# A change to a kernel

A Trainium2 kernel in Tile. Each change is traced through the code before it is run; then its result is given, and at the end why.

## The inputs

From the reference program:

~~~python
kernel_name = 'mk_conv_preact_d1_conv_nchw256_8b64b0'
def setup_inputs(seed: int = 0):
    np.random.seed(seed)
    _w = jnp.asarray
    def _rec_inputs():
        import jax
        import jax.numpy as jnp
        _gk = jax.random.key(seed)
        x = 7.22e-05 + 1 * jax.random.normal(jax.random.fold_in(_gk, 1), (32, 256, 32, 32), jnp.float32)
        return x
    x = _rec_inputs()
    def _L0_conv_setup():
        import jax, jax.numpy as jnp
        import numpy as np
        N_HEADS = 8
        EMBED_C = 256
        OUT_C = 256
        MASK_CENTER = True
        def _to_multihead(t):
            B, C, S = t.shape
            return jnp.transpose(t.reshape(B, N_HEADS, C // N_HEADS, S), (0, 1, 3, 2))
        key = jax.random.key(seed)
        ks = jax.random.split(key, 5)
        B, C, H, W = (32, 256, 32, 32)
        x = jax.random.normal(ks[0], (B, C, H, W), dtype=jnp.float32)
        s = 1.0 / np.sqrt(C)
        q_w = jax.random.normal(ks[1], (EMBED_C, C), dtype=jnp.float32) * s
        q_b = jax.random.normal(ks[2], (EMBED_C,), dtype=jnp.float32) * s
        kv_w = jax.random.normal(ks[3], (EMBED_C + OUT_C, C), dtype=jnp.float32) * s
        kv_b = jax.random.normal(ks[4], (EMBED_C + OUT_C,), dtype=jnp.float32) * s
        return {'x': x, 'q_w': q_w, 'q_b': q_b, 'kv_w': kv_w, 'kv_b': kv_b}
    _L0_conv_all = _L0_conv_setup()
    _L0_conv_in = {k: v for k, v in _L0_conv_all.items() if k in ('q_w', 'q_b', 'kv_w', 'kv_b', )}
    del _L0_conv_all
    return {
        "x": x,
        "L0_conv_q_w": _L0_conv_in["q_w"],
        "L0_conv_q_b": _L0_conv_in["q_b"],
        "L0_conv_kv_w": _L0_conv_in["kv_w"],
        "L0_conv_kv_b": _L0_conv_in["kv_b"],
    }
~~~

## The kernel

This version passes the check below. Parts that the changes do not touch are left out, as marked.

~~~python
import math
from contextlib import ExitStack
import concourse.bass as bass
import concourse.tile as tile
from concourse import mybir
from concourse.masks import make_identity
from concourse._compat import with_exitstack
F32 = mybir.dt.float32
I32 = mybir.dt.int32
AF = mybir.ActivationFunctionType
ALU = mybir.AluOpType
AX = mybir.AxisListType
ENG = mybir.EngineType
PSUM = bass.MemoryType.PSUM
P = 128
HD = 32
CPG = 8
HALF = 512
MASKED = -10000.0
LOWEST = -1.0e30
# ... lines 21 to 23 left out
SHORT = 3 * P
ROW = 64
KEYS = 64
# ... lines 27 to 36 left out
):
    nc = tc.nc
    B, C, H, W = x.shape
    S = H * W
    NG = C // P
    NB = S // P
    NH = S // HALF
    BPH = HALF // P
    SCALE = 1.0 / math.sqrt(HD)
    const = ctx.enter_context(tc.tile_pool(name="const", bufs=1))
# ... lines 47 to 54 left out
    pick = const.tile([P, HD], F32, name="pick")
# ... lines 56 to 58 left out
    nc.gpsimd.affine_select(
        out=avg, in_=avg, pattern=[[-CPG, P // CPG], [0, CPG]],
        compare_op=ALU.is_ge, fill=0.0, base=0, channel_multiplier=1,
    )
    nc.gpsimd.affine_select(
        out=avg, in_=avg, pattern=[[CPG, P // CPG], [0, CPG]],
        compare_op=ALU.is_ge, fill=0.0, base=CPG - 1, channel_multiplier=-1,
# ... lines 66 to 69 left out
    inv_last = const.tile([P, 4, HALF // HD], F32, name="inv_last")
    place = const.tile([P, 1], mybir.dt.uint32, name="place")
    nc.gpsimd.iota(place, pattern=[[0, 1]], base=0, channel_multiplier=1)
# ... lines 73 to 76 left out
    wT = const.tile([P, NG, 3 * C], F32, name="wT")
    qk_bias = const.tile([P, 2, NG], F32, name="qk_bias")
    v_bias_col = const.tile([P, NG], F32, name="v_bias_col")
    def unshifted():
        live = {}
# ... lines 82 to 84 left out
        xpool = tc.alloc_tile_pool(name="xpool", bufs=4)
        def load_part(b, g, cols):
            if (g, cols.start) == (0, 0):
                live["x", b] = xpool.tile([P, NG, S], F32, tag="x", name=f"x_{b}")
            nc.sync.dma_start(out=live["x", b][:, g, cols], in_=x_in[b, :, g, cols])
        def load(b):
            width = S if b else HALF
            for g in range(NG):
                for at in range(0, S, width):
                    load_part(b, g, slice(at, at + width))
        load(0)
        work = tc.alloc_tile_pool(name="work", bufs=2)
        qkpool = tc.alloc_tile_pool(name="qkpool", bufs=2)
        epool = tc.alloc_tile_pool(name="epool", bufs=3)
        small = tc.alloc_tile_pool(name="small", bufs=2)
        dram = tc.alloc_tile_pool(name="dram", bufs=2, space=bass.MemoryType.DRAM)
        ps_s = tc.alloc_tile_pool(name="ps_s", bufs=2, space=PSUM)
        ps_t = tc.alloc_tile_pool(name="ps_t", bufs=1, space=PSUM)
        ps_o = tc.alloc_tile_pool(name="ps_o", bufs=1, space=PSUM)
        pools = [xpool, work, qkpool, epool, small, dram, ps_s, ps_t, ps_o]
        def lone(name):
            return ps_o.tile([P, HALF], F32, tag="acc", name=name)
        def room(name):
            at = live.pop("room", None)
            if at is None:
                at = ps_s.tile([P, 2, HALF], F32, tag="sT", name=name)
                live["room"] = at
                return at[:, 0, :]
            return at[:, 1, :]
        def load_weights(junk):
# ... lines 115 to 118 left out
            for n, w in enumerate((q_w, kv_w[0:C], kv_w[C : 2 * C])):
                live["wn", n] = epool.tile([P, 4, SHORT], F32, tag=f"eh{n}", bufs=1, name=f"wn_{n}")[:, :NG, :C]
                nc.sync.dma_start(out=live["wn", n], in_=w.rearrange("(o p) c -> p o c", p=P))
            nc.sync.dma_start(out=qk_bias[:, 0, :], in_=q_b.rearrange("(g p) -> p g", p=P))
            nc.sync.dma_start(out=qk_bias[:, 1, :], in_=kv_b[0:C].rearrange("(g p) -> p g", p=P))
            nc.sync.dma_start(out=v_bias_col, in_=kv_b[C : 2 * C].rearrange("(g p) -> p g", p=P))
        def turn_weights(n):
            wn = live["wn", n]
            pt = ps_s.tile([P, 2, HALF], F32, tag="sT", name=f"wt_{n}")
            for cc in range(NG):
                for o in range(NG):
                    nc.tensor.transpose(pt[:, cc, o * P : (o + 1) * P], wn[:, o, cc * P : (cc + 1) * P], ident)
            nc.scalar.copy(wT[:, :, n * C : (n + 1) * C], pt[:, :, :C])
        def keep_busy(n, width=P):
# ... lines 133 to 147 stand in the diff
        def norm_channels(b, g):
            if g == 0:
                live["mv", b] = small.tile([P, NG, 2], F32, tag="mv", name=f"mv_{b}")
                live["st", b] = small.tile([P, NG, NH * 6], F32, tag="st", bufs=1, name=f"st_{b}")
            st = live["st", b][:, g, :].rearrange("p (c s) -> p c s", c=NH)
            def one(c):
                nc.vector.bn_stats(st[:, c, :], live["x", b][:, g, c * HALF : (c + 1) * HALF])
            steps = [lambda c=c: one(c) for c in range(NH)]
            if b == 0:
                steps.append(lambda: nc.vector.bn_aggr(live["mv", b][:, g, :], st))
            return steps
# ... lines 159 to 170 left out
        def norm_groups(b):
# ... lines 172 to 174 left out
            return [lambda g=g: nc.vector.bn_aggr(mv[:, g, :], live["eight", b][:, :, g, :]) for g in range(NG)] + [
                lambda: nc.vector.tensor_scalar(mean, mv[:, :, 0], -1.0, None, ALU.mult),
                lambda: nc.vector.tensor_scalar(rstd, mv[:, :, 1], 1e-5, None, ALU.add),
            ]
        def norm_mean(b):
            mv = live["mv", b]
            pm = lone(f"pm_{b}")
            product(pm[:, :NG], avg, mv[:, :, 0])
            live["dev", b] = small.tile([P, NG], F32, tag="dev", bufs=1, name=f"dev_{b}")
# ... lines 184 to 191 left out
        def norm_variance(b):
            pv = lone(f"pv_{b}")
            product(pv[:, :NG], avg, live.pop(("dev", b)))
# ... lines 195 to 204 left out
        def norm_apply(b, hf, g, which=(0, 1)):
            if (g, which[0]) == (0, 0):
                live["xn", b, hf] = work.tile([P, NG, HALF], F32, tag="xn", bufs=2, name=f"xn_{b}_{hf}")
            xn, xt = live["xn", b, hf][:, g, :], live["x", b][:, g, hf * HALF : (hf + 1) * HALF]
            rstd = live["rstd", b][:, g : g + 1]
            for s in which:
                to, of = blocks(xn, s), blocks(xt, s, s == 1)
                if (b, hf, s) == (0, 0, 1):
                    nc.scalar.activation(to, live["less_mean"][:, g], AF.Identity, scale=rstd)
                elif b == 0:
                    nc.vector.tensor_scalar(to, of, live["minus_mean", b][:, g : g + 1], rstd, ALU.add, ALU.mult)
                else:
                    nc.scalar.activation(to, of, AF.Identity, bias=live["shift", b][:, g : g + 1], scale=rstd)
        def project_qk(b, g, n, hf, bank=room):
            key = ("qk"[n], b, g)
            if hf == 0:
                live[key] = qkpool.tile([P, S], F32, tag="qk"[n], name=f"{'qk'[n]}_{b}_{g}")
# ... lines 222 to 231 stand in the diff
            if (g, n, hf) == (1, 1, 0):
                nc.scalar.sem_inc(copied, 1)
        def project_v(b, n, bank=room):
# ... lines 235 to 246 stand in the diff
            def qk(n, g, hf, *bank):
                return lambda: project_qk(b, g, n, hf, *bank)
            def v(n, *bank):
                return lambda: project_v(b, n, *bank)
            early = [lone] if b == 0 else []
            return [
                qk(0, 0, 0, *early), qk(1, 0, 0), qk(0, 0, 1, *early), v(0, *early), qk(1, 0, 1), qk(0, 1, 0, lone),
# ... lines 254 to 279 stand in the diff
            order, waits = [], 0
            for word in VISITS[i][4].split():
                if word == "W":
                    order.append(waits)
# ... lines 284 to 290 stand in the diff
                if isinstance(op, int) or op[2] is None:
                    continue
                later = [
                    m for m in range(n + 1, len(order))
                    if not isinstance(order[m], int) and order[m][2] == op[2] and order[m][0] != op[0]
                ]
                if later:
                    met = [k for k in order[n : later[0]] if isinstance(k, int)]
                    raised[met[-1], op[:2]] = n
            begin = order.index(0)
            ends = {n: k for (k, _), n in raised.items()}
            for n, k in ends.items():
                order_of = [m for m, x in enumerate(order) if x == k and isinstance(x, int)]
# ... lines 304 to 337 stand in the diff
            banks = [ps_s.tile([P, 2, HALF], F32, tag="sT", name=f"sT_{name}_{a}") for a in range(2)]
            tri = ps_t.tile([P, 3 * HALF], F32, tag="tri", name=f"tri_{name}")
            long_of = {j: banks[a][:, n, :] for a in range(2) for n, j in enumerate(heads[a])}
            first, rest = [], []
            for n, op in enumerate(order):
                if isinstance(op, int):
                    live["free", op] = live.get(("free", op), 0) + list(ends.values()).count(op)
                    wait = nc.tensor.wait_ge(bank_free[op], live["free", op])
                    for ins in first:
                        tc.declare_no_dep(wait.ins, ins.ins, reason="the semaphore orders them")
# ... lines 348 to 351 left out
                if op[2] is not None:
                    if n < begin:
                        tc.no_tile_sem_insts.add(ins.ins.name)
                        first.append(ins)
                    else:
                        rest.append(ins)
            for lo in rest:
                for ins in first:
                    tc.declare_no_dep(lo.ins, ins.ins, reason="the semaphore orders them")
            for a in range(2):
                step = heads[a][1] - heads[a][0]
                nc.scalar.activation(e[:, heads[a][0] : heads[a][1] + 1 : step, :], banks[a], AF.Exp)
            if v == N - 3:
                nc.scalar.sem_inc(begun, 1)
            exp = nc.scalar.activation(
                eh[:, :, :wide], tri.rearrange("p (j q) -> p j q", q=SHORT)[:, :, :wide], AF.Exp
            )
            for ins in first:
                tc.add_to_no_dep_group(f"first_{name}", ins.ins)
                tc.add_to_no_dep_group("first", ins.ins)
            tc.declare_no_dep(exp.ins, group=f"first_{name}", reason="through the last products")
            tc.declare_fence(exp.ins, group=f"first_{name}")
            live["e", b, g, "L", i], live["e", b, g, "H", i] = e, eh
            mask(b, g, i)
        def tile_of(b, g, at):
            kind, i, cols = at
            return live["e", b, g, kind, i][:, :, cols]
        def values(b, v, part):
            g, i = divmod(v, len(VISITS))
            hf, *parts = PRODUCTS[i]
            total = sum(map(len, parts))
            for n, (at, kb, of) in enumerate(parts[part], part * len(parts[0])):
                first, last = FIRST[hf] == i and n == 0, LAST[hf] == i and n == total - 1
                if first:
                    live["acc"] = lone(f"acc_{b}_{g}_{hf}")
                acc, e = live["acc"], tile_of(b, g, at)
                for j in range(4):
                    h = 4 * g + j
                    nc.tensor.matmul(
                        acc[HD * j : HD * (j + 1), of], lhsT=live["v", b][:, kb, h * HD : (h + 1) * HD],
                        rhs=e[:, j, :], start=first, stop=last, skip_group_check=True,
                    )
            if part and LAST[hf] == i:
                if (b, g, hf) == (B - 1, NG - 1, NH - 1):
                    live["num", b, NH * g + hf] = acc
                else:
                    num = work.tile([P, HALF], F32, tag="num", bufs=8, name=f"num_{b}_{g}_{hf}")
                    nc.scalar.copy(num, acc)
                    live["num", b, NH * g + hf] = num
        def add_keys(b, v):
            g, i = divmod(v, len(VISITS))
            def one(to, at):
                to = tile_of(b, g, to)
                nc.vector.tensor_add(to, to, tile_of(b, g, at))
            hf = PRODUCTS[i][0]
            if LAST[hf] == i:
                live["sum", b, g, hf] = live["e", b, g, "L", hf]
            return [lambda pair=pair: one(*pair) for pair in ADDS[i]]
        def in_turn(chains):
            chains = [list(c) for c in chains]
            while any(chains):
# ... lines 413 to 415 left out
        def fold(b, n, rows):
            total = live["sum", b, *divmod(n, NH)]
            if (n, rows) == (1, HD):
                nc.gpsimd.drain()
            if (n, rows) == (1, 2 * HD):
                nc.gpsimd.wait_ge(begun, b + 1)
            if (n, rows) == (3, 2 * HD):
                nc.gpsimd.wait_ge(copied, b + 2)
            nc.gpsimd.dma_start(out=total[:rows], in_=total[rows : 2 * rows], accum_op=ALU.add)
        def stack(b, n):
            if n == 0:
                live["folded", b] = work.tile([P, 4, HALF], F32, tag="folded", bufs=1, name=f"folded_{b}")
            total = live.pop(("sum", b, *divmod(n, NH)))
            nc.sync.dma_start(out=live["folded", b][n * HD : (n + 1) * HD], in_=total[:HD])
        def sum_folded(b, heads):
            if heads.start == 0:
                live["rows", b] = small.tile([P, ROW], F32, tag="rows", name=f"rows_{b}")
            def turn(j):
                live["turned", j] = small.tile([P, HALF], F32, tag="turned", name=f"turned_{b}_{j}")
                nc.vector.transpose(live["turned", j], live["folded", b][:, j, :])
            def reduce(j):
                nc.vector.tensor_reduce(
                    live["rows", b][:, j * HALF // HD : (j + 1) * HALF // HD],
                    live.pop(("turned", j)).rearrange("p (k r) -> p k r", r=HD), AX.X, ALU.add,
                )
            return [lambda j=j, f=f: f(j) for f in (turn, reduce) for j in heads]
        def sum_keys(pd, e, of, start=True, stop=True):
            for j in range(4):
                nc.tensor.matmul(
                    pd[HD * j : HD * (j + 1), of], lhsT=pick, rhs=e[:, j, :],
                    start=start, stop=stop, skip_group_check=True,
                )
        def sums(n, parts, more=True):
# ... lines 449 to 451 left out
            for k, (at, of) in enumerate(parts):
                sum_keys(
                    live["pd", n], tile_of(B - 1, n // NH, at), of, start and k == 0, k == len(parts) - 1 and not more
# ... lines 455 to 457 left out
            elif not more:
                live["den", n] = small.tile([P, HALF], F32, tag="den", bufs=2, name=f"den_{n}")
                nc.scalar.copy(live["den", n], live["pd", n])
        def check(b):
            rows = live["rows", b]
            def both():
                nc.vector.scalar_tensor_tensor(in_range, rows, SUM_MIN, in_range, ALU.is_ge, ALU.mult)
                nc.vector.scalar_tensor_tensor(in_range, rows, SUM_MAX, in_range, ALU.is_le, ALU.mult)
            return [both]
        def invert(b, between=lambda: None):
            rows = live["rows", b]
# ... lines 469 to 471 left out
            nc.vector.reciprocal(inv, rows)
# ... lines 473 to 476 left out
            nc.sync.dma_start(
                out=spread.rearrange("a n j (m c) -> (n j m) a c", c=HD), in_=turned.rearrange("p (a c) -> p a c", a=2),
            )
        def with_scores(ahead=0):
            v = live["visit"]
            more = [n for i in range(v + 1, v + 1 + ahead) for n in PROGRAMS[i % len(VISITS)][1].values()]
            nc.sync.wait_ge(bank_free[0], live["free", 0] + more.count(0))
        def spread_inverses(b, h):
            if h == 0:
                live["rb", b] = work.tile([P, 4, HALF], F32, tag="rb", bufs=1, name=f"rb_{b}")
            nc.sync.dma_start(
                out=live["rb", b][h * HD : (h + 1) * HD],
                in_=live["spread", b][h // 2, :, h % 2, :].unsqueeze(0).broadcast_to([HD, 4, HALF]),
            )
        def invert_here(b, n, within=slice(0, HALF)):
            if ("rb", b) not in live:
                live["rb", b] = work.tile([P, 4, HALF], F32, tag="folded", bufs=1, name="rb_last")
            k = (within.stop - within.start) // HD
            turned = small.tile([P, HALF], F32, tag="turned", name=f"turned_{b}_{n}_{within.start}")[:, : k * HD]
            inv = inv_last[:, n, within.start // HD : within.stop // HD]
            return [
                lambda: nc.vector.transpose(turned, live["den", n][:, within]),
                lambda: nc.vector.reciprocal(inv, turned.rearrange("p (k r) -> p k r", r=HD)[:, :, 0]),
                lambda: nc.vector.transpose(
                    live["rb", b][:, n, within].rearrange("p (k r) -> p k r", r=HD),
                    inv.unsqueeze(2).broadcast_to([P, k, HD]),
                ),
            ]
        def finish(b, n, within=slice(0, HALF), later=None, queue=nc.sync):
            g, hf = divmod(n, NH)
# ... lines 507 to 519 stand in the diff
                if later is None:
# ... lines 521 to 530 stand in the diff
            last = inv_last.rearrange("p n k -> p (n k)")
            bounds = [small.tile([P, ROW], F32, tag=tag, name=f"{tag}_last") for tag in ("rows", "inv")]
            nc.gpsimd.tensor_scalar(bounds[0], last, 1.0 / SUM_MAX, None, ALU.is_ge)
            nc.gpsimd.tensor_scalar(bounds[1], last, 1.0 / SUM_MIN, None, ALU.is_le)
            pc = room("pc")
            for n, part in enumerate([in_range] + bounds):
                nc.tensor.matmul(pc[0:1, :ROW], lhsT=ones, rhs=part, start=n == 0, stop=n == 2)
            count = const.tile([1, 1], F32, name="count")
            nc.scalar.activation(pc[0:1, :ROW], pc[0:1, :ROW], AF.Identity, accum_out=count)
            inside = const.tile([1, 1], I32, name="inside")
            nc.scalar.copy(inside, count)
# ... lines 542 to 579 stand in the diff
        FIRST, LAST = (0, 2), (1, 4)
# ... lines 581 to 593 stand in the diff
                (("L", 1, Q(2, 4)), ("D", 3, Q(0, 2))),
# ... lines 595 to 605 stand in the diff
        def when(i, f, where=at):
            where.setdefault(i, []).append(f)
        def prepare(b, whens):
            for n, f in zip(whens, [
                lambda: norm_channels(b, 0), lambda: norm_channels(b, 1), lambda: norm_gather(b), lambda: norm_spread(b),
                lambda: norm_groups(b), lambda: norm_rstd(b),
            ] + [lambda hf=hf, g=g: norm_apply(b, hf, g) for hf, g in ((0, 0), (0, 1), (1, 0))]
              + [lambda s=s: norm_apply(b, 1, 1, (s,)) for s in range(2)]):
                if n is None:
                    in_turn([f() or []])
                elif isinstance(n, tuple):
                    n[1].setdefault(n[0], []).insert(len(beside.get(n[0], ())) if n[1] is beside else 0, f)
                else:
                    when(n, f, after)
        def between():
            for chain in live["chains"]:
                if chain:
                    chain.pop(0)()
                    return
        PROJECT = (-5, -4, -2, -3, 0, 1, 1, -1, 2, 4, 3, 6)
        PREPARE = (-13, -12, -10, -10, -9, -8, -7, -6, -4, -4, -3)
        SUMS = (4, 6, 8, 11)
        STACK = (6, 9, 11, 14)
        LOAD = 5
        SPREAD = (1, 1, 3, 4)
        FINISH = (N + 11, N + 11, N + 12, N + 13)
        every = range(4)
        ALIGN = 52, 0, 16
        with tc.manual_schedule(engines={ENG.PE, ENG.Activation, ENG.DVE, ENG.Pool, ENG.SP}):
            junk = small.tile([P, 1], F32, tag="most", name="junk")
            nc.scalar.activation(junk, ones, AF.Exp)
            load_weights(junk)
            for _ in range(ALIGN[0]):
                nc.vector.drain()
            for _ in range(ALIGN[1]):
                nc.gpsimd.wait_ge(live["arrived"], 1)
            keep_busy(56, HD)
# ... lines 643 to 645 left out
            keep_busy(6, HD)
            odd = work.tile([P, 4, HALF], F32, tag="folded", bufs=1, name="less_mean")[:, 0, :]
            live["less_mean"] = odd.rearrange("p (g n t) -> p g n t", g=NG, t=P)
            for g in range(NG):
                nc.scalar.activation(
                    live["less_mean"][:, g], blocks(live["x", 0][:, g, :HALF], 1, True), AF.Identity,
# ... lines 652 to 657 left out
            for _ in range(ALIGN[2]):
                nc.sync.drain()
            norm_deviation(0)
            norm_variance(0)
            turn_weights(0)
            norm_rstd(0)
            for hf in range(NH):
                for g in range(NG):
                    norm_apply(0, hf, g)
                if hf == 0:
                    turn_weights(1)
                    keep_busy(1)
                    turn_weights(2)
                    nc.vector.tensor_scalar_mul(qk_bias[:, 0, :], qk_bias[:, 0, :], SCALE)
            units = projections(0)
            for n, f in zip((None, None, 0, None, 0, 1, 1, 1) + PROJECT[8:], units):
                if n is None:
                    f()
                else:
                    when(n, f)
            if B > 1:
                prepare(1, (None, None, None, None, (1, beside), 2, 3, 4, 6, 6, 7))
            for b in range(B):
                first, last = b * N, b == B - 1
                if b >= 1:
                    for n, f in zip(PROJECT, projections(b)):
                        when(first + n, f)
                if b >= 2:
                    for n in range(NG * NH):
                        cols = slice(n % NH * HALF, (n % NH + 1) * HALF)
                        v = max(first - 2 * N + LOAD, 0)
                        if n % NH == 0:
                            when(v, lambda n=n: with_scores(n // NH))
                        when(v, lambda b=b, n=n, cols=cols: load_part(b, n // NH, cols))
                    prepare(b, [
                        (first + n, {5: at}.get(k, beside)) if k in (0, 1, 4, 5) else first + n for k, n in enumerate(PREPARE)
                    ])
                if not last:
                    for n in every:
                        v = first + SUMS[n]
                        when(v, lambda b=b, n=n: fold(b, n, 2 * HD), at if n == 0 else after)
                        when(v + 1, lambda b=b, n=n: fold(b, n, HD), after)
                        when(first + STACK[n], lambda b=b, n=n: stack(b, n), at if n else after)
                    late = b == B - 2
                    v = first + N + (4 if late else 5)
                    when(v, lambda b=b: sum_folded(b, every[:2]), beside)
                    when(v + 1, lambda b=b: sum_folded(b, every[2:]), beside)
# ... lines 705 to 710 left out
                    if not late:
                        when(first + FINISH[0], lambda b=b: check(b), beside)
                    for n in every:
                        v = first + (N + 8 + n // 2 if late else FINISH[n])
                        later = None if late else lambda send, first=first, v=v, n=n: when(*((first + 2 * N + 3, send) if n < 2 else (v + 1, send, after)))
                        when(v, lambda b=b, n=n, later=later: finish(b, n, later=later), beside)
                else:
                    when(first + 4, lambda: sums(0, WHOLE_OF[:1], False), after)
                    when(first + 7, lambda: sums(1, WHOLE_OF[1:2], False))
                    when(first + 8, lambda: sums(2, WHOLE_OF[2:3] + FIRST_ROWS, False))
                    for n, v in enumerate((6, 7, 8)):
                        when(first + v, lambda b=b, n=n: in_turn([invert_here(b, n)]), after)
                        when(first + v, lambda b=b, n=n: in_turn([finish(b, n)]), after)
            for i in range(B * N + 1):
                live["visit"] = i
                live.pop("room", None)
                if i < B * N:
                    scores(*divmod(i, N))
                b, v = divmod(i - 1, N)
                if i == B * N:
                    sums(3, FOURTH, False)
                live["chains"] = [f() for f in beside.pop(i, ())]
                if i:
                    values(b, v, 0)
                for f in at.pop(i, ()):
# ... lines 736 to 740 left out
                if i == B * N - 1:
                    sums(3, WHOLE_OF[3:] + SECOND + THIRD)
                for f in after.pop(i, ()):
                    f()
            assert not at and not after and not beside
# ... lines 746 to 748 left out
        for ins in nc.cur_bb.bb.instructions:
            if "TilePoolBoundary op=release" in ins.concise():
                tc.declare_no_dep(ins, group="first", reason="exponentials behind them are waited for")
        return inside
    def shifted():
        with ExitStack() as inner:
            pool = inner.enter_context(tc.tile_pool(name="g_pool", bufs=1))
            ps = inner.enter_context(tc.tile_pool(name="g_ps", bufs=1, space=PSUM))
            v_bias = pool.tile([P, C], F32, name="v_bias")
            nc.sync.dma_start(out=v_bias, in_=kv_b[C : 2 * C].rearrange("(o c) -> o c", o=1).broadcast_to([P, C]))
# ... lines 759 to 761 left out
            nc.gpsimd.iota(hidden_i, pattern=[[-P, NB]], base=S, channel_multiplier=-1)
# ... lines 763 to 766 left out
            nc.gpsimd.affine_select(
                out=mask, in_=mask, pattern=[[-1, 2 * S]],
                compare_op=ALU.is_gt, fill=LOWEST, base=S, channel_multiplier=1,
# ... lines 770 to 772 left out
            nc.gpsimd.affine_select(
                out=head_rows, in_=head_rows, pattern=[[-HD, 4]],
                compare_op=ALU.is_ge, fill=0.0, base=0, channel_multiplier=1,
            )
            nc.gpsimd.affine_select(
                out=head_rows, in_=head_rows, pattern=[[HD, 4]],
                compare_op=ALU.is_ge, fill=0.0, base=HD - 1, channel_multiplier=-1,
# ... lines 780 to 782 left out
            for j in range(4):
                nc.gpsimd.memset(head_cols[:, j * (P + HD) : j * (P + HD) + HD], 1.0)
            with tc.For_i(0, B, 1) as b:
                xt = pool.tile([P, NG, S], F32, name="g_x")
                nc.sync.dma_start(out=xt, in_=x_in[bass.ds(b, 1)].rearrange("o p g s -> p (o g) s"))
                mv = pool.tile([P, NG, 2], F32, name="g_mv")
                for g in range(NG):
                    st = pool.tile([P, NH, 6], F32, name="g_st")
                    for c in range(NH):
                        nc.vector.bn_stats(st[:, c, :], xt[:, g, c * HALF : (c + 1) * HALF])
                    nc.vector.bn_aggr(mv[:, g, :], st)
                pp = ps.tile([P, HALF], F32, name="g_pp")
                nc.tensor.matmul(pp[:, :NG], lhsT=avg, rhs=mv[:, :, 0], start=True, stop=True)
                mean = pool.tile([P, NG], F32, name="g_mean")
                nc.scalar.activation(mean, pp[:, :NG], AF.Identity, scale=-1.0)
                dev = pool.tile([P, NG], F32, name="g_dev")
                nc.gpsimd.tensor_tensor(dev, mv[:, :, 0], mean, ALU.add)
# ... lines 800 to 805 left out
                xn = pool.tile([P, NG, S], F32, name="g_xn")
# ... lines 807 to 821 left out
                with tc.For_i(0, NG, 1) as g:
                    qk = pool.tile([P, 2 * S], F32, name="g_qk")
                    for n in range(2):
                        nc.gpsimd.tensor_copy(still, wT[:, :, bass.ds(n * C + g * P, P)])
                        for hf in range(NH):
                            for cc in range(NG):
                                nc.tensor.matmul(
                                    pp, lhsT=still[:, cc, :], rhs=xn[:, cc, hf * HALF : (hf + 1) * HALF],
# ... lines 830 to 837 left out
                    with tc.For_i(0, NB, 1) as i, tc.For_i(0, 4, 1) as j:
# ... lines 839 to 873 left out
                        cols = bass.ds(g * S + i * P, P)
# ... lines 875 to 886 left out
def kernel(**inputs):
# ... lines 888 to 894 left out
    for name in _INS:
        a = _np.ascontiguousarray(inputs[name])
        arrays[f"in_{name}_dram"] = a
        args.append(nc.dram_tensor(f"in_{name}_dram", a.shape, _mybir.dt.from_np(a.dtype), kind="ExternalInput").ap())
    shape = inputs["x"].shape
    args.append(nc.dram_tensor("out_0_dram", shape, _mybir.dt.float32, kind="ExternalOutput").ap())
# ... lines 901 to 904 left out
~~~

## The check

Each version is built for the chip and then run in the instruction-level simulator with its race detector on. The run must end, and the outputs must be finite and agree with the reference within bounds. A version can fail by a data race, a semaphore race, a deadlock, NaN or inf, wrong values, a read of memory that it has not written, or a refusal by the build. The simulator fills memory that was never written with NaN and refuses most reads of bytes that still belong to an earlier tile. Tile gives a tile its slot at its first write; tiles of one tag take their slots in the order in which the code first writes them, while other ready work may be reordered; a deadlock over slots is found when the kernel is built.

## Change 1, to the kernel above

~~~diff
--- before.py
+++ after.py
@@ -133,15 +133,12 @@
             pt = ps_s.tile([P, 2, HALF], F32, tag="sT", name="busy")
             for _ in range(n):
                 nc.tensor.matmul(pt[:width, 0, :width], lhsT=ident[:, :width], rhs=ident[:, :width], start=True, stop=True)
-        def product(out, lhsT, rhs, start=True, stop=True, more=1):
+        def product(out, lhsT, rhs, start=True, stop=True):
             for c in range(P // HD):
-                part, n = slice(HD * c, HD * (c + 1)), more if c == 0 else 1
-                width = rhs.shape[-1] // n
-                for k in range(n):
-                    cols = slice(k * width, (k + 1) * width)
-                    nc.tensor.matmul(
-                        out[part, cols], lhsT=lhsT[:, part], rhs=rhs[:, cols], start=start, stop=stop, skip_group_check=True
-                    )
+                part = slice(HD * c, HD * (c + 1))
+                nc.tensor.matmul(
+                    out[part], lhsT=lhsT[:, part], rhs=rhs, start=start, stop=stop, skip_group_check=True
+                )
         def blocks(tokens, s, turned=False):
             of = tokens.rearrange("p (n t) -> p n t", t=P)[:, s::2, :]
             return of[:, :, ::-1] if turned else of
@@ -221,11 +218,12 @@
                 live[key] = qkpool.tile([P, S], F32, tag="qk"[n], name=f"{'qk'[n]}_{b}_{g}")
             cols = slice(hf * HALF, (hf + 1) * HALF)
             pp = bank(f"pp_{b}_{g}_{n}_{hf}")
-            for cc in range(NG):
-                product(
-                    pp, wT[:, cc, n * C + g * P : n * C + (g + 1) * P], live["xn", b, hf][:, cc, :],
-                    start=cc == 0, stop=cc == NG - 1, more=2 if (g, n, cc) == (0, 0, NG - 1) else 1,
-                )
+            for s in range(2):
+                for cc in range(NG):
+                    product(
+                        blocks(pp, s), wT[:, cc, n * C + g * P : n * C + (g + 1) * P],
+                        blocks(live["xn", b, hf][:, cc, :], s, n == 0 and s == 1), start=cc == 0, stop=cc == NG - 1,
+                    )
             nc.scalar.activation(
                 live[key][:, cols], pp, AF.Identity, bias=qk_bias[:, n, g : g + 1], scale=(SCALE, 1.0)[n],
             )
@@ -235,12 +233,12 @@
             if n == 0:
                 live["v", b] = work.tile([P, NB, C], F32, tag="v", name=f"v_{b}")
             pp = bank(f"ppv_{b}_{n}").rearrange("p (s c) -> p s c", c=C)
-            hf, at = divmod(2 * n * P, HALF)
+            hf, at = divmod(2 * n, BPH)
             for s in range(2):
-                tokens = slice(at + s * P, at + (s + 1) * P)
                 for cc in range(NG):
                     product(
-                        pp[:, s, :], live["xn", b, hf][:, cc, tokens], wT[:, cc, 2 * C : 3 * C], start=cc == 0, stop=cc == NG - 1,
+                        pp[:, s, :], live["xn", b, hf][:, cc, (at + s) * P : (at + s + 1) * P], wT[:, cc, 2 * C : 3 * C],
+                        start=cc == 0, stop=cc == NG - 1,
                     )
             nc.scalar.copy(live["v", b][:, 2 * n : 2 * n + 2, :], pp)
         def projections(b):
@@ -250,30 +248,40 @@
                 return lambda: project_v(b, n, *bank)
             early = [lone] if b == 0 else []
             return [
-                qk(0, 0, 0, *early), qk(1, 0, 0), qk(0, 0, 1, *early), v(0, *early), qk(1, 0, 1), qk(0, 1, 0, lone),
-                qk(1, 1, 0), v(1), v(2), v(3), qk(0, 1, 1), qk(1, 1, 1, lone),
+                qk(0, 0, 0, *early), qk(1, 0, 0), qk(0, 0, 1, *early), qk(1, 0, 1), v(0, lone), v(1, *early),
+                qk(0, 1, 0), qk(1, 1, 0), qk(0, 1, 1, lone), v(2), qk(1, 1, 1), v(3),
             ]
         def both(label, kb, first, width, at=0):
-            return [(label, c, at, kb, first, width) for c in (0, KEYS)]
-        def row(kb, blocks, more=()):
+            return [(label, c, [at], kb, first, width) for c in (0, KEYS)]
+        def pair(kb):
             return [
-                ("o", 0, 0, kb + 1, (kb + 1) * P, KEYS), ("o", KEYS, 0, kb + 1, (kb + 1) * P, P),
-                ("e", 0, KEYS, kb, kb * P, blocks * P),
-                ("e", KEYS, P, kb, kb * P + KEYS, blocks * P - KEYS),
-            ] + list(more)
+                ("e", 0, [0], kb, kb * P, 2 * P), ("e", KEYS, [KEYS], kb, kb * P + KEYS, 2 * P - KEYS),
+                ("o", 0, [2 * P], kb + 1, (kb + 1) * P + KEYS, KEYS), ("o", KEYS, [0, 2 * P], kb + 1, (kb + 1) * P, P),
+            ]
         def pieces(i):
             kb, first, short, _, _ = VISITS[i]
             ops = {}
             for j in range(4):
-                for label, c, at, k, q, width in short:
-                    at += j * SHORT
-                    while width:
-                        bank = at // HALF
-                        n = min(width, (bank + 1) * HALF - at)
-                        ops.setdefault((j, label, bank), []).append((j, c, bank, at, k, q, n))
-                        at, q, width = at + n, q + n, width - n
+                for label, c, places, k, q, width in short:
+                    width //= len(places)
+                    parts = {}
+                    for n, at in enumerate(places):
+                        at, of, left = at + j * SHORT, q + n * width, width
+                        while left:
+                            bank = at // HALF
+                            n = min(left, (bank + 1) * HALF - at)
+                            parts.setdefault(bank, []).append((at, of, n))
+                            at, of, left = at + n, of + n, left - n
+                    for bank, of in parts.items():
+                        step = of[-1][0] - of[0][0]
+                        ops.setdefault((j, label, bank), []).append(
+                            (j, c, bank, of[0][0], k, of[0][1], sum(n for _, _, n in of), step)
+                        )
                 for label, a, b in (("L", 0, HALF), ("La", 0, HALFBANK), ("Lb", HALFBANK, HALF)):
-                    ops[j, label, None] = [(j, c, None, a, kb, first + a, b - a) for c in (0, KEYS)]
+                    ops[j, label, None] = [(j, c, None, a, kb, first + a, b - a, 0) for c in (0, KEYS)]
+                if i == 0:
+                    ops[j, "L", None] = [(j, 0, None, 0, kb, first, HALF, 0), (j, KEYS, None, KEYS, kb, first + KEYS, HALF - KEYS, 0)]
+                    ops[j, "z", None] = [(j, KEYS, None, 0, BPH, BPH * P + KEYS, KEYS, 0)]
             return ops
         def program(i):
             named = pieces(i)
@@ -284,7 +292,7 @@
                     waits += 1
                 else:
                     j, label = int(word[0]), word[1:]
-                    key = (j, label, None) if label[0] == "L" else (j, label[:-1], int(label[-1]))
+                    key = (j, label, None) if label[0] in "Lz" else (j, label[:-1], int(label[-1]))
                     order += named[key]
             raised = {}
             for n, op in enumerate(order):
@@ -304,34 +312,44 @@
                 assert n < begin <= order_of[0]
             return order, ends, begin
         def score(b, g, to, op):
-            j, c, _, at, kb, first, width = op
+            j, c, _, at, kb, first, width, step = op
             rows = slice(HD * j, HD * (j + 1))
+            to, of = to[c : c + KEYS, at : at + max(width, step + width // 2)], live["q", b, g][rows, first : first + width]
+            if step:
+                to, of = [part.rearrange("p (a t) -> p a t", t=width // 2) for part in (to, of)]
+                to = to[:, :: 2 * step // width, :]
             return nc.tensor.matmul(
-                to[c : c + KEYS, at : at + width], lhsT=live["k", b, g][rows, kb * P + c : kb * P + c + KEYS],
-                rhs=live["q", b, g][rows, first : first + width], start=True, stop=True, skip_group_check=True,
+                to, lhsT=live["k", b, g][rows, kb * P + c : kb * P + c + KEYS], rhs=of, start=True, stop=True, skip_group_check=True
             )
-        def select(to, of, odd):
+        def select(to, of, odd=0, first=0):
             nc.gpsimd.affine_select(
-                out=to, in_=of, pattern=[[0, 4], [(1, -1)[odd], P]], compare_op=ALU.is_gt, fill=0.0, base=0,
-                channel_multiplier=(-1, 1)[odd],
+                out=to, in_=of, pattern=[[0, 4], [1, to.shape[-1]]], compare_op=ALU.is_gt, fill=0.0,
+                base=first - (P - 1 if odd else 0), channel_multiplier=1 if odd else -1,
             )
         def mask(b, g, i):
             e, eh = live["e", b, g, "L", i], live["e", b, g, "H", i]
             if i == 0:
-                select(e[:, :, :P], e[:, :, :P], 0)
+                corner = live["e", b, g, "C", i] = epool.tile([P, 4, P], F32, tag="c", bufs=1, name=f"corner_{b}_{g}")
+                select(corner[:, :, KEYS:], e[:, :, :KEYS], first=KEYS)
+                select(e[:, :, :P], e[:, :, :P])
                 nc.gpsimd.memset(e[0:1, :, 0:1], 1.0)
+                nc.gpsimd.tensor_copy(corner[:KEYS, :, KEYS:], eh[:KEYS, :, :KEYS])
+                select(eh[:, :, :P], eh[:, :, :P], 1)
+            elif i == 2:
+                select(live["e", b, g, "C", 0][:, :, :KEYS], eh[:, :, :KEYS])
                 select(eh[:, :, :P], eh[:, :, :P], 1)
             elif i < 4:
-                square = epool.tile([P, 4, 2 * P], F32, tag="d", bufs=3, name=f"diagonal_{b}_{g}_{i}")
+                square = epool.tile([P, 4, 2 * P], F32, tag="d", bufs=2, name=f"diagonal_{b}_{g}_{i}")
                 live["e", b, g, "D", i] = square
-                for s in range(2):
-                    select(square[:, :, s * P : (s + 1) * P], eh[:, :, (1 - s) * KEYS : (3 - s) * KEYS], s)
+                select(square[:, :, :P], eh[:, :, :P])
+                for n in (0, 1):
+                    select(square[:, :, P + n * KEYS : P + (n + 1) * KEYS], eh[:, :, 2 * n * P : 2 * n * P + KEYS], 1, n * KEYS)
         def scores(b, v):
             g, i = divmod(v, len(VISITS))
             name = f"{b}_{g}_{i}"
             _, _, short, sooner, _ = VISITS[i]
             order, ends, begin = PROGRAMS[i]
-            wide = max(at + width for _, _, at, _, _, width in short)
+            wide = max(at[-1] + width // len(at) for _, _, at, _, _, width in short)
             e = epool.tile([P, 4, HALF], F32, tag="e0" if i < 2 else "e", bufs=4 if i < 2 else 3, name=f"e_{name}")
             eh = epool.tile([P, 4, SHORT], F32, tag=f"eh{(b * N + v) % 3}", bufs=1, name=f"eh_{name}")
             heads = [sooner, [j for j in range(4) if j not in sooner]]
@@ -507,13 +525,8 @@
             cols = slice(hf * HALF + within.start, hf * HALF + within.stop)
             num, rb, xt = live["num", b, n], live["rb", b][:, n, within], live["x", b]
             num = num[:, within]
-            start, count = within.start // P, (within.stop - within.start) // P
-            def add(s):
-                nc.vector.scalar_tensor_tensor(
-                    blocks(rb, s), blocks(num, s, (start + s) % 2 == 1), v_bias_col[:, g : g + 1],
-                    blocks(xt[:, g, cols], s), ALU.add, ALU.add,
-                )
             def end():
+                nc.vector.scalar_tensor_tensor(rb, num, v_bias_col[:, g : g + 1], xt[:, g, cols], ALU.add, ALU.add)
                 if cols.start == 0:
                     nc.vector.tensor_copy(rb[:, 0:1], xt[:, g, 0:1])
                 send = lambda: queue.dma_start(out=x_out[b, :, g, cols], in_=rb)
@@ -521,10 +534,7 @@
                     send()
                 else:
                     later(send)
-            parts = min(count, 2)
-            return [lambda: nc.vector.tensor_mul(num, num, rb)] + [lambda s=s: add(s) for s in range(parts - 1)] + [
-                lambda: (add(parts - 1), end())
-            ]
+            return [lambda: nc.vector.tensor_mul(num, num, rb), end]
         def end_last(b):
             both = [slice(0, HALF - P), slice(HALF - P, HALF)]
             in_turn([invert_here(b, 3, part) for part in both])
@@ -542,38 +552,36 @@
             in_turn([finish(b, 3, part, queue=nc.sync if part.start == 0 else nc.scalar) for part in both])
             return inside
         Q = lambda a, b: slice(int(a * P), int(b * P))
-        WHOLE = "1s0 2s1 3s2 0L 2L 1L 3L W 0s0 1s1 W 2s2"
         VISITS = [
-            (0, 0, both("s", 1, P, 3 * P), (0, 2), WHOLE),
-            (0, HALF, row(2, 2), (2, 3), "2e2 1e1 3La 0e0 0o0 3Lb 2L 1L 0L W 3e2 3o2 2e1 W 1o0 2o1 1e0"),
             (
-                1, HALF, row(4, 1, both("x", 5, 6 * P, P + KEYS, P + KEYS)), (2, 3),
-                "1e1 2x2 0x0 3Lb 0o0 1x1 2Lb 0e0 3La 1Lb 2La W 0Lb 3o2 1La 3x2 W 2o1 0La 2e1 1o0 3e2 1e0 2x1",
+                0, 0, [
+                    ("y", 0, [0], 4, 4 * P + KEYS, KEYS), ("s", 0, [KEYS], 1, P + KEYS, 3 * P - KEYS),
+                    ("s", KEYS, [0], 1, P, 3 * P),
+                ], (2, 3), "2s2 0z 1s1 0y0 3L 0s0 2L 1z 1L 3z 2z 0L W 3s2 2s1 2y1 W 1s0 3y2 1y0",
             ),
+            (0, HALF, pair(2), (2, 3), "1o1 2o2 3La 0o0 1e1 0e0 2L 1L 3Lb 0L W 3o2 2e1 3e2 W 1o0 1e0 2o1"),
             (
-                2, HALF, row(6, 2, both("x", 5, 7 * P + KEYS, KEYS, 2 * P + KEYS)), (0, 1),
-                "3x2 1o0 2o1 0Lb 1e0 2e1 3e2 1Lb 3o2 0La 2Lb 1La 3Lb W 0o0 2La 0e0 3La 1e1 0x0 W 2e2 2x2 1x1",
+                1, HALF, [
+                    ("a", 0, [0], 4, 4 * P, KEYS), ("o", 0, [KEYS], 5, 5 * P + KEYS, 3 * P - KEYS),
+                    ("o", KEYS, [0], 5, 5 * P, 3 * P),
+                ], (2, 3), "2o2 1o1 3L 0o0 0a0 2L 1L 0L W 3o2 2o1 2a1 W 1o0 1a0 3a2",
             ),
-            (3, HALF, both("s", 4, 5 * P, 3 * P), (0, 2), WHOLE),
+            (2, HALF, pair(6), (2, 3), "1o1 2o2 3La 0o0 1e1 0e0 2L 1L 3Lb 0L W 3o2 2e1 3e2 W 1o0 1e0 2o1"),
+            (3, HALF, both("s", 4, 5 * P, 3 * P), (0, 2), "1s0 2s1 3s2 0L 2L 1L 3L W 0s0 1s1 W 2s2"),
         ]
         N = NG * len(VISITS)
         PROGRAMS = [program(i) for i in range(len(VISITS))]
         PRODUCTS = [
             (0, [], [(("L", 0, Q(0, 4)), 0, Q(0, 4))]),
             (
-                0, [(("H", 0, Q(0, 3)), 1, Q(1, 4)), (("H", 1, Q(1.5, 2.5)), 2, Q(3, 4))],
+                0, [(("H", 0, Q(0, 3)), 1, Q(1, 4)), (("H", 1, Q(1, 2)), 2, Q(3, 4))],
                 [(("D", 1, Q(0, 1)), 2, Q(2, 3)), (("D", 1, Q(1, 2)), 3, Q(3, 4))],
             ),
             (1, [(("L", 1, Q(0, 4)), 0, Q(0, 4))], [(("L", 2, Q(0, 4)), 1, Q(0, 4))]),
-            (
-                1, [(("L", 3, Q(0, 4)), 2, Q(0, 4)), (("H", 2, Q(1.5, 3)), 5, Q(2, 3.5))], [
-                    (("H", 3, Q(2.5, 3)), 5, Q(3.5, 4)),
-                    (("D", 2, Q(0, 1)), 4, Q(0, 1)), (("D", 2, Q(1, 2)), 5, Q(1, 2)),
-                ],
-            ),
+            (1, [(("L", 3, Q(0, 4)), 2, Q(0, 4)), (("H", 2, Q(0, 3)), 5, Q(1, 4))], [(("C", 0, Q(0, 1)), 4, Q(0, 1))]),
             (
                 1, [(("L", 4, Q(0, 4)), 3, Q(0, 4)), (("H", 4, Q(0, 3)), 4, Q(1, 4))], [
-                    (("H", 3, Q(1.5, 2.5)), 6, Q(3, 4)), (("D", 3, Q(0, 1)), 6, Q(2, 3)), (("D", 3, Q(1, 2)), 7, Q(3, 4)),
+                    (("H", 3, Q(1, 2)), 6, Q(3, 4)), (("D", 3, Q(0, 1)), 6, Q(2, 3)), (("D", 3, Q(1, 2)), 7, Q(3, 4)),
                 ],
             ),
         ]
@@ -581,13 +589,13 @@
         ADDS = [
             [],
             [
-                (("L", 0, Q(1, 4)), ("H", 0, Q(0, 3))), (("L", 0, Q(3, 4)), ("H", 1, Q(1.5, 2.5))),
+                (("L", 0, Q(1, 4)), ("H", 0, Q(0, 3))), (("L", 0, Q(3, 4)), ("H", 1, Q(1, 2))),
                 (("L", 0, Q(2, 4)), ("D", 1, Q(0, 2))),
             ],
-            [(("L", 1, Q(2, 3.5)), ("H", 2, Q(1.5, 3))), (("L", 1, Q(0, 4)), ("L", 2, Q(0, 4)))],
+            [(("L", 1, Q(1, 4)), ("H", 2, Q(0, 3))), (("L", 1, Q(0, 4)), ("L", 2, Q(0, 4)))],
             [
-                (("L", 1, Q(3, 4)), ("H", 3, Q(1.5, 2.5))), (("L", 1, Q(0, 2)), ("D", 2, Q(0, 2))),
-                (("L", 1, Q(3.5, 4)), ("H", 3, Q(2.5, 3))), (("L", 1, Q(0, 4)), ("L", 3, Q(0, 4))),
+                (("L", 1, Q(0, 1)), ("C", 0, Q(0, 1))), (("L", 1, Q(3, 4)), ("H", 3, Q(1, 2))),
+                (("L", 1, Q(0, 4)), ("L", 3, Q(0, 4))),
             ],
             [
                 (("L", 1, Q(1, 4)), ("H", 4, Q(0, 3))), (("L", 1, Q(0, 4)), ("L", 4, Q(0, 4))),
@@ -595,11 +603,10 @@
             ],
         ]
         WHOLE_OF = [(("L", n % NH, Q(0, 4)), Q(0, 4)) for n in range(NG * NH)]
-        FIRST_ROWS = [(("H", 0, Q(0, 3)), Q(1, 4)), (("D", 1, Q(0, 2)), Q(2, 4)), (("H", 1, Q(1.5, 2.5)), Q(3, 4))]
-        SECOND = [(("L", 2, Q(0, 4)), Q(0, 4)), (("H", 2, Q(1.5, 3)), Q(2, 3.5))]
+        FIRST_ROWS = [(("H", 0, Q(0, 3)), Q(1, 4)), (("D", 1, Q(0, 2)), Q(2, 4)), (("H", 1, Q(1, 2)), Q(3, 4))]
+        SECOND = [(("L", 2, Q(0, 4)), Q(0, 4)), (("H", 2, Q(0, 3)), Q(1, 4))]
         THIRD = [
-            (("L", 3, Q(0, 4)), Q(0, 4)), (("D", 2, Q(0, 2)), Q(0, 2)),
-            (("H", 3, Q(1.5, 2.5)), Q(3, 4)), (("H", 3, Q(2.5, 3)), Q(3.5, 4)),
+            (("L", 3, Q(0, 4)), Q(0, 4)), (("C", 0, Q(0, 1)), Q(0, 1)), (("H", 3, Q(1, 2)), Q(3, 4)),
         ]
         FOURTH = [(("D", 3, Q(0, 2)), Q(2, 4)), (("L", 4, Q(0, 4)), Q(0, 4)), (("H", 4, Q(0, 3)), Q(1, 4))]
         at, after, beside = {}, {}, {}
@@ -622,8 +629,8 @@
                 if chain:
                     chain.pop(0)()
                     return
-        PROJECT = (-5, -4, -2, -3, 0, 1, 1, -1, 2, 4, 3, 6)
-        PREPARE = (-13, -12, -10, -10, -9, -8, -7, -6, -4, -4, -3)
+        PROJECT = (-5, -4, -3, -2, -4, -1, 0, 1, 1, 2, 3, 4)
+        PREPARE = (-13, -12, -10, -10, -9, -8, -7, -6, -5, -4, -4)
         SUMS = (4, 6, 8, 11)
         STACK = (6, 9, 11, 14)
         LOAD = 5
@@ -670,13 +677,13 @@
                     turn_weights(2)
                     nc.vector.tensor_scalar_mul(qk_bias[:, 0, :], qk_bias[:, 0, :], SCALE)
             units = projections(0)
-            for n, f in zip((None, None, 0, None, 0, 1, 1, 1) + PROJECT[8:], units):
+            for n, f in zip((None,) * 5 + (0,) + PROJECT[6:], units):
                 if n is None:
                     f()
                 else:
                     when(n, f)
             if B > 1:
-                prepare(1, (None, None, None, None, (1, beside), 2, 3, 4, 6, 6, 7))
+                prepare(1, (None, None, None, None, (1, beside), 2, 3, 4, 5, 6, 6))
             for b in range(B):
                 first, last = b * N, b == B - 1
                 if b >= 1:
~~~

### Trace

1. Hunks in order.
 - `product` loses `more`.
 - `project_qk` loops over `s` with `blocks(pp, s)`, and reverses the odd blocks for q only.
 - `project_v` only rewrites its index.
 - `projections` gets a new order and new `lone` uses (tag `acc`, one slot).
 - `both`, `pair`, `pieces` and `program` get place lists, a step and a `z` label.
 - `score` writes a strided PSUM output; `select` and `mask` change, tag `c` is new, tag `d` goes from 3 to 2 slots.
 - `wide` changes.
 - `finish` drops its block reversal.
 - `VISITS`, `PRODUCTS`, `ADDS`, `FIRST_ROWS`, `SECOND`, `THIRD`, `PROJECT` and `PREPARE` get new values.

2. Does the split projection lose a partial sum? In one bank and quadrant the order is s0 cc0 (start), s0 cc1, s1 cc0 (start), s1 cc1. The Trainium skill's PSUM page says a start clears bits over the whole bank but not data. The s0 group is complete by then, and the s1 columns are disjoint. `for cc in range(NG)` inside `s` closes this. Both sides are [.., 2, 128]; the moving operand has step -1 for q's odd blocks, a plain element step.

3. Token order. `norm_apply` stores odd blocks reversed. q is turned back, so queries are natural; k and v stay reversed in odd blocks, which agree with each other. `finish` adds `num` and `xt` in natural order, with one PSUM input at most (`num` in the last piece). Consistent.

4. `pieces(1)`, with `pair(2)` and head bases 0, 384, 768, 1152.
 - Head 0: e and o in bank 0; o at c=64 has places 0 and 256, step 256, width 128.
 - Head 1: e banks 0, 1; o bank 0 (c=64 only) and bank 1.
 - Head 2: e is 768..1023, bank 1; o banks 1, 2.
 - Head 3: all in bank 2.
 The program names 1o1 2o2 0o0 1e1 0e0 3o2 2e1 3e2 1o0 1e0 2o1: eleven keys, all present, none missing. `n` is reused inside the while loop, but `q + n * width` is computed before that.

5. `score` with step 256: the slice is max(128, 256+64) = 320 columns, 5 groups of 64, `::4` gives groups 0 and 4. The source is 2 groups of 64. Shapes agree; head 3 ends at 1472, below 1536.

6. Do different row tiles meet in a bank? Visit 1: W0 separates 1o1/1e1 from 2e1 and 2o2 from 3o2; W1 separates 0o0/0e0 from 1o0. Visit 0: 2s2 before W0 then 3s2; 1s1 before W0 then 2s1, 2y1; 0y0/0s0 before W1 then 1s0, 1y0. Visit 2 has the same form with `a`. After the waits each bank has a single head. Every `met` is non-empty and every ending op precedes `begin`, so the assertion holds. Each W0 is met by 4 increments (two heads, two column halves); the next visit's increments are behind the wait on the same engine. The `z` and `L` ops stay in their own head's bank.

7. Is every exponentiated byte written? Visit 0, L bank: rows 0..63 columns 0..511; rows 64..127 columns 64..511; z fills rows 64..127 columns 0..63. tri: y 0..63 and s 64..383 above, s 0..383 below; `wide` 384. Visit 1: `wide` = 320; columns 0..63 are e above and o below, 64..255 e, 256..319 o. Visit 2 is like visit 0. No gap.

8. Masks. Even: first+q-p > 0. Odd: first-127+q+p > 0.
 - Visit 0: corner columns 64..127 come from `e` before `e` is masked; rows 64..127 hold block 4's keys against queries 576..639, kept for q+64 > p. Rows 0..63 are then replaced by y through `tensor_copy`, all legal pairs. The in-place select zeroes z's place, since q < 64 ≤ p.
 - The odd select zeroes y's place: q ≤ 63 and 127-p ≥ 64.
 - Visit 2: corner columns 0..63 come from `a`; block 5's rows become zero since q < p. This precedes the in-place select.
 - Visit 1: the square's first half is key block 2; its second half is from columns 0..63 and 256..319 with first 0 and 64. All correct.
 The copy and selects keep each partition in place, so the Q7 cores see only their own rows; all operands are SBUF.

9. Coverage. Half 0: block 0 L0, 1 H0, 2 D1 and H1 at 128..255 (queries 384..511), 3 D1. Half 1: 0..3 L1..L4; 4 C and H4; 5 H2; 6 and 7 D3 and H3. `PRODUCTS`, and the last batch's lists, match; `ADDS` match where printed. A line of `ADDS[4]` is not shown.

10. Slots. C is written at visits 0 and 2 and read at i=4 by `values(…, 3)`; the next C is written at visit 5, which no earlier reader needs. D is written at visits 1, 3, 6, 8; readers are at i=2, 5, 7 or 8, 10, so two slots suffice. Space falls: 4096 bytes less for `d`, 2048 more for `c`.

11. Does visit 0 now read q and k of half 1 in time? The units are at -3 and -2; batch 0 does them before the loop. g=1 is complete at 3, before visit 5. v0 is at -4, v1 at -1 (0 for batch 0) before i=2; v2 at 2 before i=4; v3 at 4 before i=5. Tag `q`: q(b,0) is first written at -5, and the old g=0 tile is last read at -6. q(b,1) at 0 follows the old g=1's last read at -1.

12. `xn` has two slots. xn(b,0) is written at -7 = old 3; the old one is last read at old 1. xn(b,1) is written at -5 = old 5; the old one is last read at old 4 by v3. Batch 1 uses 3, 4, 5, 6, 6: same margins. Half 1 is ready at -4, before -3.

13. Could `lone` block behind an open `acc`? q011 is lone at i=1, v0 lone at old i=6. There part 0 of `PRODUCTS[0]` is empty, and `acc` of half 0 is opened only in part 1, whose matmul comes after `at`. The previous half ended at i=5 or i=0. Batch 0's v1 is lone at i=0, where no values run. No cycle.

14. 0z writes `banks[1]` before 3L writes `banks[0]`. Slots then swap roles; both wait only for earlier ScalarE reads, which need nothing later from TensorE. `copied` is still raised at i=1, and `fold` waits behind that visit's mask, so Pool is not needed to reach it.

15. Weighing: no fault found. The riskiest new access is the corner tile, which packs three sources; `select(corner[:, :, KEYS:], e[:, :, :KEYS], first=KEYS)` before the in-place select closes it. What remains are the hidden lines around the fences and `sums`. The forecast is a pass.

Verdict before the run: it passes the check (chance of passing: 82 in 100).

### Result

The version passed the check. It also gave the right result on a Trainium2 chip.

## Why change 1 passed

A near version read memory that it had not written, or went out of bounds:

~~~text
RuntimeError: Attempt to read data for sbuf tensor k_0_0_349 (id: 34) accessed memory that's uninitialized
~~~

From that version to this one:

~~~diff
--- before.py
+++ after.py
@@ -219,10 +219,9 @@
             cols = slice(hf * HALF, (hf + 1) * HALF)
             pp = bank(f"pp_{b}_{g}_{n}_{hf}")
-            for cc in range(NG):
-                of = live["xn", b, hf][:, cc, :]
-                for s in range(2):
+            for s in range(2):
+                for cc in range(NG):
                     product(
-                        blocks(pp, s), wT[:, cc, n * C + g * P : n * C + (g + 1) * P], blocks(of, s, n == 0 and s == 1),
-                        start=cc == 0, stop=cc == NG - 1,
+                        blocks(pp, s), wT[:, cc, n * C + g * P : n * C + (g + 1) * P],
+                        blocks(live["xn", b, hf][:, cc, :], s, n == 0 and s == 1), start=cc == 0, stop=cc == NG - 1,
                     )
             nc.scalar.activation(
@@ -250,6 +249,6 @@
             early = [lone] if b == 0 else []
             return [
-                qk(0, 0, 0, *early), qk(1, 0, 0), qk(0, 0, 1, *early), v(0, *early), qk(1, 0, 1), qk(0, 1, 0, lone),
-                qk(1, 1, 0), v(1), v(2), v(3), qk(0, 1, 1), qk(1, 1, 1, lone),
+                qk(0, 0, 0, *early), qk(1, 0, 0), qk(0, 0, 1, *early), qk(1, 0, 1), v(0, lone), v(1, *early),
+                qk(0, 1, 0), qk(1, 1, 0), qk(0, 1, 1, lone), v(2), qk(1, 1, 1), v(3),
             ]
         def both(label, kb, first, width, at=0):
@@ -631,6 +630,6 @@
                     chain.pop(0)()
                     return
-        PROJECT = (-5, -4, -2, -3, 0, 1, 1, -1, 2, 4, 3, 6)
-        PREPARE = (-13, -12, -10, -10, -9, -8, -7, -6, -4, -4, -3)
+        PROJECT = (-5, -4, -3, -2, -4, -1, 0, 1, 1, 2, 3, 4)
+        PREPARE = (-13, -12, -10, -10, -9, -8, -7, -6, -5, -4, -4)
         SUMS = (4, 6, 8, 11)
         STACK = (6, 9, 11, 14)
@@ -679,5 +678,5 @@
                     nc.vector.tensor_scalar_mul(qk_bias[:, 0, :], qk_bias[:, 0, :], SCALE)
             units = projections(0)
-            for n, f in zip((None, None, 0, None, 0, 1, 1, 1) + PROJECT[8:], units):
+            for n, f in zip((None,) * 5 + (0,) + PROJECT[6:], units):
                 if n is None:
                     f()
@@ -685,5 +684,5 @@
                     when(n, f)
             if B > 1:
-                prepare(1, (None, None, None, None, (1, beside), 2, 3, 4, 6, 6, 7))
+                prepare(1, (None, None, None, None, (1, beside), 2, 3, 4, 5, 6, 6))
             for b in range(B):
                 first, last = b * N, b == B - 1
~~~

Visit 0 now needs the second half of q and k. Its program has `0z`, whose op is `(j, KEYS, None, 0, BPH, BPH * P + KEYS, KEYS, 0)`. It reads k and q columns 576 to 639, and `0y0` reads k from 512. In the loop `scores(*divmod(i, N))` comes before `at.pop(i, ())`, so a unit placed at 0 is too late.

In the near version batch 0 used `(None, None, 0, None, 0, ...)`. `qk(0, 0, 1, *early)` and `qk(1, 0, 1)` both fell at 0, after the scores of visit 0. The simulator then refused a read of `k_0_0`, likely in `0z`. Later batches had `qk(1, 0, 1)` at 0 as well.

This version makes `qk(1, 0, 1)` the fourth unit and runs five with `(None,) * 5`. `PROJECT` starts -5, -4, -3, -2. The rule comes from the code and the message.

The near diff removes a second fault: with `cc` outside `s`, the start of block set 1 clears the bank's written-bits, so set 0's second product overwrites its first. The Trainium skill's PSUM page states this clearing. `for s in range(2)` outside `for cc in range(NG)` finishes each group first.

The trace in hindsight. The forecast was right. Step 11 decided it: it placed the second-half units at -3 and -2, and before the loop for batch 0. Step 2 closed the accumulation order. Recounted: eleven keys in visit 1, 320 columns for step 256, four increments for W0, 4096 bytes less against 2048 more, and `xn` rewritten at old 3 and old 5 after last reads at old 1 and old 4. One remark in step 9 is false: it says that a line of `ADDS[4]` is not shown, but the kernel prints it, `(("L", 1, Q(2, 4)), ("D", 3, Q(0, 2))),`, between two parts marked as standing in the diff. That line adds block set D of visit 3 to queries of the third and fourth blocks, so the coverage holds. Step 13 rested partly on left-out lines: the place of `values` part 1. The pass settles the doubt left about the fences and `sums` for this run.

To carry over. When a visit's program gains an operand from another token half, place every unit that produces that operand before that visit's `scores` call, in the first batch's own schedule as well as the steady one. When a product is split within a PSUM bank, check that each group ends before the next start in the same quadrant.
